# A change to a kernel

A Trainium2 kernel in Tile. Each change is traced through the code before it is run; then its result is given, and at the end why.

## The inputs

From the reference program:

~~~python
kernel_name = 'mk_xattn_seq_d2_seqx_r4_e4fad8'
~~~

The reference program's inputs, by name, type and shape:

~~~text
x: float32 [4, 512, 320]
ctx_2048: float32 [4, 512, 512]
fside_S_0: float32 [512]
L0_xattn_Wq: float32 [320, 320]
L0_xattn_Wk: float32 [320, 512]
L0_xattn_Wv: float32 [320, 512]
L0_xattn_Wk_ip: float32 [320, 512]
L0_xattn_Wv_ip: float32 [320, 512]
L0_xattn_Wo: float32 [320, 320]
L0_xattn_bo: float32 [320]
L1_xattn_W_q: float32 [320, 320]
L1_xattn_W_k: float32 [512, 320]
L1_xattn_W_v: float32 [512, 320]
L1_xattn_W_k_ip: float32 [512, 320]
L1_xattn_W_v_ip: float32 [512, 320]
L1_xattn_W_out: float32 [320, 320]
L1_xattn_b_out: float32 [320]
~~~

## The kernel

This version passes the check below.

~~~python
from contextlib import ExitStack
import concourse.bass as bass
import concourse.tile as tile
from concourse import mybir
from concourse.masks import make_identity
from concourse._compat import with_exitstack
F32 = mybir.dt.float32
FPR = mybir.dt.float32r
AF = mybir.ActivationFunctionType
ALU = mybir.AluOpType
AX = mybir.AxisListType
PSUM = bass.MemoryType.PSUM
DRAM = bass.MemoryType.DRAM
B, S, C, L, E = 4, 512, 320, 512, 512
H, HD = 20, 16
NTEXT0 = 77
NTEXT1 = 508
NIP = 4
CCH = [(0, 128), (128, 128), (256, 64)]
RATE = 0.8
GOFF = [0, 512, 896, 1152]
NEG = -1.0e30
def f32(ap):
    return ap.bitcast(F32)
@with_exitstack
def xattn_kernel(
    ctx: ExitStack,
    tc: tile.TileContext,
    xT,
    ctxT,
    txtT,
    ipT,
    wk,
    wkt,
    wv,
    wvt,
    wkip1,
    wvip1,
    wq0,
    wo0,
    wq1,
    wo1,
    bo,
    bout,
    mask,
    ind,
    bdm,
    rowm,
    outT,
):
    nc = tc.nc
    const = ctx.enter_context(tc.tile_pool(name="const", bufs=1))
    dram = ctx.enter_context(tc.tile_pool(name="dram", bufs=1, space=DRAM))
    kd = [dram.tile([B, 2, C, L], F32, name=f"kd{i}") for i in range(2)]
    qd = [dram.tile([B, 2, C, S], F32, name=f"qd{i}") for i in range(2)]
    vd = [dram.tile([B, 5 - i, 128, H * 32], F32, name=f"vd{i}") for i in range(2)]
    ghd = dram.tile([B, 128, 4, 512], F32, name="ghd")
    gld = dram.tile([B, 128, 1280], F32, name="gld")
    indd = dram.tile([2, 8, 4, L], F32, name="indd")
    ident = const.tile([128, 128], F32, name="ident")
    make_identity(nc, ident)
    n2st = const.tile([128, 32], F32, name="n2st")
    nc.gpsimd.memset(n2st, 0.0)
    nc.gpsimd.memset(n2st[:, 21:22], 4.0)
    def split(hi, lo, src, scale=None):
        if scale is None:
            nc.scalar.copy(hi, src)
            nc.vector.tensor_tensor(lo, src, f32(hi), ALU.subtract)
        else:
            nc.scalar.activation(hi, src, AF.Copy, scale=scale)
            nc.vector.scalar_tensor_tensor(lo, src, scale, f32(hi), ALU.mult, ALU.subtract)
    def mm3(ps, terms):
        n = 3 * len(terms)
        k = 0
        for ah, al, bh, bl in terms:
            for a, b in ((ah, bh), (ah, bl), (al, bh)):
                nc.tensor.matmul(ps, a, b, start=(k == 0), stop=(k == n - 1))
                k += 1
    wsd = dram.tile([3, 128, 2, 3, C], F32, name="wsd")
    bwd = dram.tile([B, 80, 2, C], F32, name="bwd")
    def spill(dst, b, r0, hi, lo, c0, c1):
        n = hi.shape[0]
        for t, a in enumerate((hi, lo)):
            nc.sync.dma_start(out=dst[b, t, r0 : r0 + n, c0:c1], in_=f32(a))
    kp = ctx.enter_context(tc.tile_pool(name="kp", bufs=1))
    qp = ctx.enter_context(tc.tile_pool(name="qp", bufs=3))
    vp = ctx.enter_context(tc.tile_pool(name="vp", bufs=2))
    pp0 = ctx.enter_context(tc.tile_pool(name="pp0", bufs=5))
    xp = ctx.enter_context(tc.tile_pool(name="xp", bufs=2))
    ap_ = ctx.enter_context(tc.tile_pool(name="ap", bufs=1))
    tp = ctx.enter_context(tc.tile_pool(name="tp", bufs=3))
    sm = ctx.enter_context(tc.tile_pool(name="sm", bufs=1))
    ndp = ctx.enter_context(tc.tile_pool(name="ndp", bufs=4, space=DRAM))
    pss = ctx.enter_context(tc.tile_pool(name="pss", bufs=2, space=PSUM))
    pst = ctx.enter_context(tc.tile_pool(name="pst", bufs=2, space=PSUM))
    psz = ctx.enter_context(tc.tile_pool(name="psz", bufs=2, space=PSUM))
    psx = ctx.enter_context(tc.tile_pool(name="psx", bufs=2, space=PSUM))
    kst = [kp.tile([104, 4, L], FPR, name=f"kst{i}") for i in range(2)]
    pre_ctx = ExitStack()
    pw = pre_ctx.enter_context(tc.tile_pool(name="pw", bufs=1))
    chp = pre_ctx.enter_context(tc.tile_pool(name="chp", bufs=5))
    stage = pre_ctx.enter_context(tc.tile_pool(name="stage", bufs=1))
    def ptile(shape, dt, nm):
        return pp0.tile(shape, dt, tag="P", name=nm)
    def hl(nm):
        eh = tp.tile([128, S], FPR, tag="eh", name="eh" + nm, bufs=2)
        el = tp.tile([128, S], FPR, tag="el", name="el" + nm, bufs=2)
        return eh, el
    def zt():
        return psz.tile([128, 512], F32, tag="z", name="z")
    def stage_rows(src, n, alloc=None):
        rows = src.shape[0]
        nk = (rows + 127) // 128
        raw = (alloc or ptile)([128, nk, n], F32, "raw")
        for k in range(0, nk, 2):
            r0, r1 = k * 128, min(rows, k * 128 + 256)
            nf = (r1 - r0) // 128
            if nf:
                nc.sync.dma_start(
                    out=raw[:, k : k + nf, :],
                    in_=src[r0 : r0 + nf * 128, :].rearrange("(k p) c -> p k c", p=128),
                )
            if r0 + nf * 128 < r1:
                w = r1 - r0 - nf * 128
                nc.sync.dma_start(out=raw[:w, k + nf, :], in_=src[r0 + nf * 128 : r1, :])
        return raw
    def load512(w, n, alloc, nm):
        hi = alloc([128, 4, n], FPR, nm + "h")
        lo = alloc([128, 4, n], FPR, nm + "l")
        for k in range(0, 4, 2):
            raw = stage_rows(w[k * 128 : k * 128 + 256, :], n)
            for i in range(2):
                split(hi[:, k + i, :], lo[:, k + i, :], raw[:, i, :])
        return hi, lo
    def pwtile(shape, dt, nm):
        return pw.tile(shape, dt, name=nm)
    def chunks(src, b, raw=None):
        out = []
        if raw is None:
            raw = stage_rows(src[:, b * 512 : (b + 1) * 512], 512, None if b == 0 else rawtile)
        for k in range((src.shape[0] + 127) // 128):
            h = chp.tile([128, 512], FPR, tag="ch", name="ch")
            l = chp.tile([128, 512], FPR, tag="cl", name="cl")
            w = min(128, src.shape[0] - k * 128)
            split(h[:w], l[:w], raw[:w, k, :])
            out.append((h, l))
        return out
    def rawtile(shape, dt, nm):
        return stage.tile(shape, dt, tag="raw", name="raw")
    marks = set()
    pst_ = {}
    rx0 = stage_rows(xT[:, 0:S], S)
    pst_["rq0"] = stage_rows(wq0, C)
    pst_["x0"] = chunks(xT, 0, rx0)
    def queries0(b):
        x = pst_.pop("x0") if b == 0 else chunks(xT, b)
        if b == 0:
            pst_["wq0h"] = pwtile([128, 3, C], FPR, "wq0h")
            pst_["wq0l"] = pwtile([128, 3, C], FPR, "wq0l")
            raw = pst_["rq0"]
            for k, (c0, cw) in enumerate(CCH):
                split(pst_["wq0h"][:cw, k, :], pst_["wq0l"][:cw, k, :], raw[:cw, k, :])
        wh, wl = pst_["wq0h"], pst_["wq0l"]
        for m, (c0, cw) in enumerate(CCH):
            ps = zt()
            mm3(
                ps[:cw, :],
                [
                    (wh[:kw, k, c0 : c0 + cw], wl[:kw, k, c0 : c0 + cw], x[k][0][:kw, :], x[k][1][:kw, :])
                    for k, (k0, kw) in enumerate(CCH)
                ],
            )
            eh, el = hl("q")
            split(eh[:cw, :], el[:cw, :], ps[:cw, :], scale=0.25)
            spill(qd[0], b, c0, eh[:cw, :], el[:cw, :], 0, 512)
            yield
    def text_load():
        pst_["wkt"] = load512(wkt, C, ptile, "wkt")
        pst_["tx"] = load512(txtT, 308, ptile, "tx")
    def text_keys():
        (wh, wl), (txh, txl) = pst_["wkt"], pst_["tx"]
        for m, (c0, cw) in enumerate(CCH):
            ps = zt()
            mm3(
                ps[:cw, :308],
                [(wh[:, k, c0 : c0 + cw], wl[:, k, c0 : c0 + cw], txh[:, k, :], txl[:, k, :]) for k in range(4)],
            )
            eh, el = hl("t")
            split(eh[:cw, :308], el[:cw, :308], ps[:cw, :308])
            for t, a in enumerate((eh, el)):
                nc.sync.dma_start(
                    out=kd[0][:, t, c0 : c0 + cw, 0:NTEXT0].rearrange("b c l -> c b l"),
                    in_=f32(a)[:cw, :308].rearrange("c (b l) -> c b l", b=B),
                )
            yield
    def text_values(wvth, wvtl):
        txh, txl = pst_["tx"]
        for b in range(B):
            ps = zt()
            ts = slice(b * NTEXT0, (b + 1) * NTEXT0)
            mm3(ps[:NTEXT0, :C], [(txh[:, k, ts], txl[:, k, ts], wvth[:, k, :], wvtl[:, k, :]) for k in range(4)])
            nc.scalar.copy(vt0[:NTEXT0, :, 0:16], ps[:NTEXT0, :C].rearrange("p (h d) -> p h d", d=HD))
            nc.sync.dma_start(out=vd[0][b, 4], in_=vt0.rearrange("p h d -> p (h d)"))
            yield
    def ipnorm():
        ipt = pw.tile([128, 4, 16], F32, name="ipt")
        nc.sync.dma_start(out=ipt, in_=ipT.rearrange("(k p) n -> p k n", p=128))
        ones = pw.tile([128, 128], F32, name="ones")
        nc.gpsimd.memset(ones, 1.0)
        sq = pw.tile([128, 4, 16], F32, name="sq")
        nc.vector.tensor_tensor(sq, ipt, ipt, ALU.mult)
        ps = zt()
        for k in range(4):
            nc.tensor.matmul(ps[:, :16], ones, sq[:, k, :], start=(k == 0), stop=(k == 3))
        nrm = pw.tile([128, 16], F32, name="nrm")
        nc.scalar.activation(nrm, ps[:, :16], AF.Sqrt)
        nc.vector.tensor_scalar(nrm, nrm, 1e-12, None, ALU.max)
        nc.vector.reciprocal(rip, nrm)
        pst_["ipt"] = ipt
    def weights_spill():
        for n, w in enumerate((wo0, wq1, wo1)):
            raw = stage_rows(w, C)
            for m, (c0, cw) in enumerate(CCH):
                eh, el = hl("w")
                split(eh[:cw, :C], el[:cw, :C], raw[:cw, m, :])
                nc.sync.dma_start(out=wsd[n, :cw, 0, m, :], in_=f32(eh)[:cw, :C])
                nc.sync.dma_start(out=wsd[n, :cw, 1, m, :], in_=f32(el)[:cw, :C])
    def iptok():
        ipt = pst_["ipt"]
        vipT = pw.tile([128, 3, 16], F32, name="vipT")
        kip = pw.tile([128, 2, 3, 16], FPR, name="kip")
        for n, w in enumerate((wvip1, wkip1)):
            wr = rawtile([128, 4, C], F32, "wip")
            nc.sync.dma_start(out=wr, in_=w.rearrange("(k p) c -> p k c", p=128))
            ps = zt()
            for k in range(4):
                nc.tensor.matmul(ps[:16, :C], ipt[:, k, :], wr[:, k, :], start=(k == 0), stop=(k == 3))
            pr = tp.tile([128, S], F32, tag="ts", name="pr")
            nc.scalar.copy(pr[:16, :C], ps[:16, :C])
            for m, (c0, cw) in enumerate(CCH):
                X = psx.tile([128, 512], F32, tag="x", name="x")
                nc.tensor.transpose(X[:cw, :16], pr[:16, c0 : c0 + cw], ident[:16, :16])
                if n == 0:
                    nc.scalar.copy(vipT[:cw, m, :], X[:cw, :16])
                else:
                    split(kip[:cw, 0, m, :], kip[:cw, 1, m, :], X[:cw, :16])
            yield
        for m, (c0, cw) in enumerate(CCH):
            for t in range(2):
                nc.sync.dma_start(
                    out=kd[1][:, t, c0 : c0 + cw, NTEXT1:L].rearrange("b c l -> c b l"),
                    in_=f32(kip)[:cw, t, m, :].rearrange("c (b l) -> c b l", b=B),
                )
        raw = stage_rows(wo1, C, rawtile)
        bdmt = pw.tile([128, 3, H], F32, name="bdmt")
        nc.sync.dma_start(out=bdmt, in_=bdm)
        for b in range(B):
            bd = pw.tile([128, 3, H, NIP], F32, name=f"bd{b % 2}", tag=f"bd{b % 2}")
            ps = zt()
            for m, (c0, cw) in enumerate(CCH):
                nc.vector.tensor_tensor(
                    bd[:cw, m],
                    bdmt[:cw, m, :].unsqueeze(2).to_broadcast([cw, H, NIP]),
                    vipT[:cw, m, b * 4 : b * 4 + 4].unsqueeze(1).to_broadcast([cw, H, NIP]),
                    ALU.mult,
                )
                nc.tensor.matmul(
                    ps[:80, :C],
                    bd[:cw, m].rearrange("p h n -> p (h n)"),
                    raw[:cw, m, :],
                    start=(m == 0),
                    stop=(m == 2),
                )
            eh, el = hl("b")
            split(eh[:80, :C], el[:80, :C], ps[:80, :C])
            nc.sync.dma_start(out=bwd[b, :, 0, :], in_=f32(eh)[:80, :C])
            nc.sync.dma_start(out=bwd[b, :, 1, :], in_=f32(el)[:80, :C])
            yield
    def values(b, c, lay, i):
        isl = slice(i * 128, i * 128 + 128)
        ps = zt()
        cs = slice(lay * C, lay * C + C)
        wvh, wvl = pst_["wv"]
        mm3(ps[:, :C], [(c[k][0][:, isl], c[k][1][:, isl], wvh[:, k, cs], wvl[:, k, cs]) for k in range(4)])
        vt = vt1[i % 2] if lay else (vt0a if i == 0 else vt0)
        src = ps[:, :C].rearrange("p (h d) -> p h d", d=HD)
        if lay == 0 and i == 0:
            nc.vector.tensor_scalar(vt[:, :, 0:16], src, rowmt, None, ALU.mult)
        else:
            nc.scalar.copy(vt[:, :, 0:16], src)
        nc.sync.dma_start(out=vd[lay][b, i], in_=vt.rearrange("p h d -> p (h d)"))
    def gram(b, c, i):
        isl = slice(i * 128, i * 128 + 128)
        ps = zt()
        mm3(ps, [(c[k][0][:, isl], c[k][1][:, isl], c[k][0], c[k][1]) for k in range(4)])
        eh, el = hl("g")
        nc.scalar.copy(eh, ps)
        w = 512 - 128 * i
        nc.vector.tensor_tensor(el[:, :w], ps[:, 512 - w :], f32(eh[:, 512 - w :]), ALU.subtract)
        if w > 128:
            nc.scalar.mul(el[:, 128:w], f32(el[:, 128:w]), 2.0)
        nc.sync.dma_start(out=ghd[b, :, i, :], in_=f32(eh))
        nc.sync.dma_start(out=gld[b, :, GOFF[i] : GOFF[i] + w], in_=f32(el[:, :w]))
        nc.vector.tensor_tensor(
            vt1[i % 2][:, :, 16:20],
            ps[:, 508:512].unsqueeze(1).to_broadcast([128, H, NIP]),
            rip[:, b * 4 : b * 4 + 4].unsqueeze(1).to_broadcast([128, H, NIP]),
            ALU.mult,
        )
    def pre(b):
        yield from queries0(b)
        if b == 0:
            pst_["wk"] = load512(wk, 640, pwtile, "wk")
            c = chunks(ctxT, 0)
            pst_["wv"] = load512(wv, 640, pwtile, "wv")
        else:
            c = chunks(ctxT, b)
        wkh, wkl = pst_["wk"]
        for m in range(5):
            ps = zt()
            sl = slice(m * 128, m * 128 + 128)
            mm3(ps, [(wkh[:, k, sl], wkl[:, k, sl], c[k][0], c[k][1]) for k in range(4)])
            eh, el = hl("k")
            split(eh, el, ps)
            if m < 4:
                parts = [(m // 2, (m % 2) * 128, 0, 128)]
            else:
                parts = [(0, 256, 0, 64), (1, 256, 64, 128)]
            for lay, c0, r0, r1 in parts:
                cs = (77, 512) if lay == 0 else (0, 508)
                spill(kd[lay], b, c0, eh[r0:r1, cs[0] : cs[1]], el[r0:r1, cs[0] : cs[1]], cs[0], cs[1])
            yield
        if b == 0:
            text_load()
        for i in range(4):
            values(b, c, 0, i)
            yield
        if b == 0:
            yield from text_keys()
            wvt2 = load512(wvt, C, ptile, "wvt")
            ipnorm()
            for i in range(2):
                gram(b, c, i)
                yield
                values(b, c, 1, i)
                yield
            yield from text_values(*wvt2)
            weights_spill()
        marks.add(b)
        for i in range(2 if b == 0 else 0, 4):
            gram(b, c, i)
            yield
            values(b, c, 1, i)
            yield
        if b == B - 1:
            yield from iptok()
    maskt = const.tile([128, 4], F32, name="maskt")
    nc.sync.dma_start(out=maskt, in_=mask)
    bot = const.tile([128, 3], F32, name="bot")
    boutt = const.tile([128, 3], F32, name="boutt")
    for m, (c0, cw) in enumerate(CCH):
        nc.sync.dma_start(out=bot[:cw, m : m + 1], in_=bo[c0 : c0 + cw, :])
        nc.sync.dma_start(out=boutt[:cw, m : m + 1], in_=bout[c0 : c0 + cw, :])
    nc.gpsimd.dma_start(out=indd, in_=ind)
    rowmt = pw.tile([128, 1], F32, name="rowmt")
    nc.sync.dma_start(out=rowmt, in_=rowm)
    vt0a = pw.tile([128, H, 32], F32, name="vt0a")
    vt0 = pw.tile([128, H, 32], F32, name="vt0")
    vt1 = [pw.tile([128, H, 32], F32, name=f"vt1{i}") for i in range(2)]
    rip = pw.tile([128, 16], F32, name="rip")
    for t in [vt0a, vt0] + vt1:
        nc.gpsimd.memset(t, 0.0)
    for t in [vt0a, vt0]:
        nc.gpsimd.memset(t[:, :, 16:17], 1.0)
    for t in vt1:
        nc.gpsimd.memset(t[:, :, 20:21], 1.0)
    for t in kst:
        nc.gpsimd.memset(f32(t), 0.0)
    nc.vector.tensor_scalar(vt0a[:, :, 16:17], vt0a[:, :, 16:17], rowmt, None, ALU.mult)
    units = {}
    bst = {}
    nload = [0]
    def load(u):
        lay, b, g = u
        st = units[u] = {}
        ks = st["k"] = kst[nload[0] % len(kst)]
        nload[0] += 1
        for t, x in enumerate((0, 0, 1)):
            for par in range(2):
                nc.sync.dma_start(
                    out=f32(ks)[32 * t + 16 * par : 32 * t + 16 * par + 16, par::2, :],
                    in_=kd[lay][b, x, 64 * g : 64 * g + 64, :].rearrange("(p h r) l -> h r p l", p=2, h=2)[par],
                )
        nc.sync.dma_start(out=f32(ks)[96:104, :, :], in_=indd[lay])
        q = st["q"] = qp.tile([104, 2, S], FPR, tag="q", name="q")
        for t, x in enumerate((0, 1, 0)):
            nc.sync.dma_start(
                out=f32(q)[32 * t : 32 * t + 32, :, :],
                in_=qd[lay][b, x, 64 * g : 64 * g + 64, :].rearrange("(p r) l -> r p l", p=2),
            )
        if lay == 1 and g == 0:
            bst["ai", b] = ap_.tile([128, 4, H, NIP], F32, tag="ai", name="ai", bufs=2)
        if lay == 0 and g == 0:
            x1 = bst["x1", b] = xp.tile([128, 3, S], F32, tag="x1", name="x1")
            nc.sync.dma_start(
                out=x1[:, 0:2, :], in_=xT[0:256, b * S : (b + 1) * S].rearrange("(k p) s -> p k s", p=128)
            )
            nc.sync.dma_start(out=x1[0:64, 2, :], in_=xT[256:320, b * S : (b + 1) * S])
    def stage_s(u):
        lay, b, g = u
        st = units[u]
        ks, q = st["k"], st["q"]
        nm = sm.tile([128, 2, 2, 2, 4], F32, tag="nm", name="nm", bufs=2)
        if lay == 1:
            nc.gpsimd.memset(nm[:, :, 1, :, :], NEG)
        for j in range(4):
            p, par = j // 2, j % 2
            for sc in range(4):
                ps = pss.tile([128, 512], F32, tag="s", name="s")
                nc.tensor.matmul(ps, q[0:96, p, sc * 128 : sc * 128 + 128], ks[0:96, j, :], start=True, stop=True)
                if lay == 0:
                    rng = ((0, 0, NTEXT0), (1, NTEXT0, L))
                else:
                    rng = ((0, 0, NTEXT1),)
                for ti, a, z in rng:
                    nc.vector.tensor_reduce(nm[:, par, ti, p, sc : sc + 1], ps[:, a:z], AX.X, ALU.max, negate=True)
                if lay == 1:
                    nc.vector.tensor_copy(bst["ai", b][:, sc, 4 * g + j, :], ps[:, NTEXT1:L])
                if (j, sc) != (3, 3):
                    yield
        nps = psx.tile([128, 512], F32, tag="x", name="x")
        nc.tensor.transpose(nps[0:32, 0:128], nm.rearrange("p a b c d -> p (a b c d)"), ident)
        nt = sm.tile([32, 2, 128], FPR, tag="nt", name="nt", bufs=2)
        split(nt[:, 0, :], nt[:, 1, :], nps[0:32, 0:128])
        nd = ndp.tile([32, 2, 128], F32, tag="nd", name="nd")
        nc.sync.dma_start(out=nd, in_=f32(nt))
        for x in range(2):
            nc.sync.dma_start(
                out=f32(q)[96 + 4 * x : 100 + 4 * x, :, :].rearrange("q p (c s) -> q (p c) s", s=128),
                in_=nd[:, x, :].rearrange("(q a) s -> q a s", q=4),
            )
        yield
    def stage_st(u):
        lay, b, g = u
        st = units[u]
        ks, q = st["k"], st["q"]
        v = st["v"] = vp.tile([128, 5, 128], F32, tag="v", name="v")
        nch = 5 - lay
        nc.sync.dma_start(
            out=v[:, 0:nch, :], in_=vd[lay][b, :, :, 128 * g : 128 * g + 128].rearrange("c p m -> p c m")
        )
        P = st["P"] = []
        for j in range(4):
            pt = (pp1 if lay else pp0).tile([128, 4, S], F32, tag="P", name="P")
            P.append(pt)
            for ch in range(4):
                ps = pst.tile([128, 512], F32, tag="st", name="st")
                nc.tensor.matmul(ps, ks[:, j, ch * 128 : ch * 128 + 128], q[:, j // 2, :], start=True, stop=True)
                nc.scalar.activation(pt[:, ch, :], ps, AF.Exp)
                if (j, ch) != (3, 3):
                    yield
        v = st["v"]
        T = psx.tile([128, 512], F32, tag="x", name="x")
        for ch in range(4):
            for j in range(4):
                nc.tensor.matmul(
                    T[32 * j : 32 * j + 32, :],
                    v[:, ch, 32 * j : 32 * j + 32],
                    P[j][:, ch, :],
                    start=(ch == 0),
                    stop=(ch == 3),
                )
        ts = st["ts"] = tp.tile([128, S], F32, tag="ts", name="ts")
        nc.scalar.copy(ts, T)
        if lay == 0:
            av0(u)
        yield
    def transposes(src):
        X = psx.tile([128, 512], F32, tag="x", name="x")
        for sc in range(4):
            nc.tensor.transpose(X[:, sc * 128 : sc * 128 + 128], src[:, sc * 128 : sc * 128 + 128], ident)
        return X.rearrange("p (c j d) -> p c j d", c=4, j=4)
    def av0(u):
        lay, b, g = u
        st = units.pop(u)
        v, P = st["v"], st["P"]
        T2 = psx.tile([128, 512], F32, tag="x", name="x")
        for j in range(4):
            nc.tensor.matmul(
                T2[32 * j : 32 * j + 32, :],
                v[0:NTEXT0, 4, 32 * j : 32 * j + 32],
                P[j][0:NTEXT0, 0, :],
                start=True,
                stop=True,
            )
        ts2 = tp.tile([128, S], F32, tag="ts", name="ts")
        nc.scalar.copy(ts2, T2)
        if g == 0:
            bst["a0", b] = ap_.tile([128, 4, C], F32, tag="a0", name="a0")
        dst = bst["a0", b][:, :, 64 * g : 64 * g + 64].rearrange("p c (j d) -> p c j d", d=HD)
        for k, t in enumerate((st["ts"], ts2)):
            X4 = transposes(t)
            rz = sm.tile([128, 4, 4, 1], F32, tag="rz", name="rz", bufs=2)
            nc.vector.reciprocal(rz, X4[:, :, :, 16:17])
            rzb = rz.to_broadcast([128, 4, 4, HD])
            if k:
                tmp = sm.tile([128, 4, 4, HD], F32, tag="tmp", name="tmp")
                nc.vector.tensor_tensor(tmp, X4[:, :, :, 0:16], rzb, ALU.mult)
                nc.gpsimd.tensor_tensor(dst, dst, tmp, ALU.add)
            else:
                nc.vector.tensor_tensor(dst, X4[:, :, :, 0:16], rzb, ALU.mult)
    def stage_z(u):
        lay, b, g = u
        st = units[u]
        P = st["P"]
        if g == 0:
            gh = gp.tile([128, 4, 512], FPR, tag="gh", name="gh")
            gl = gp.tile([128, 1280], FPR, tag="gl", name="gl")
            nc.sync.dma_start(out=f32(gh), in_=ghd[b])
            nc.sync.dma_start(out=f32(gl), in_=gld[b])
            bst["g"] = (gh, gl)
        gh, gl = bst["g"]
        Y = st["Y"] = []
        for j in range(4):
            d = P[j]
            ph = php.tile([128, 4, S], FPR, tag="ph", name="ph")
            nc.scalar.mul(ph, d, 0.5)
            for jj in range(4):
                nc.gpsimd.tensor_tensor(d[:, jj, :], d[:, jj, :], f32(ph)[:, jj, :], ALU.subtract)
            for jj in range(4):
                zp = psz.tile([128, 512], F32, tag="z", name="z")
                ops = [(gh[:, i, jj * 128 : jj * 128 + 128], i) for i in range(4)]
                ops += [(gl[:, GOFF[i] + (jj - i) * 128 : GOFF[i] + (jj - i) * 128 + 128], i) for i in range(jj + 1)]
                for k, (w, i) in enumerate(ops):
                    nc.tensor.matmul(zp, w, ph[:, i, :], start=(k == 0), stop=(k == len(ops) - 1))
                nc.vector.tensor_tensor(d[:, jj, :], zp, d[:, jj, :], ALU.mult)
                if jj == 3:
                    y = yp.tile([128, S], F32, tag="y", name="y")
                    Y.append(y)
                    nc.gpsimd.tensor_tensor(d[:, 0:2, :], d[:, 0:2, :], d[:, 2:4, :], ALU.add)
                    nc.vector.tensor_tensor(y, d[:, 0, :], d[:, 1, :], ALU.add)
                yield
    def fin1(u):
        lay, b, g = u
        st = units.pop(u)
        Y, ts = st["Y"], st["ts"]
        N = psx.tile([128, 512], F32, tag="x", name="x")
        for j in range(4):
            nc.tensor.matmul(N[32 * j : 32 * j + 32, :], n2st, Y[j], start=True, stop=True)
        nc.vector.tensor_tensor(ts, N, ts, ALU.add)
        X4 = transposes(ts)
        rz = sm.tile([128, 4, 4, 1], F32, tag="rz", name="rz", bufs=2)
        nc.vector.reciprocal(rz, X4[:, :, :, 20:21])
        if g == 0:
            bst["a1", b] = al_.tile([128, 4, C], F32, tag="a1", name="a1")
            bst["tt", b] = al_.tile([128, 4, H, 6], F32, tag="tt", name="tt")
        dst = bst["a1", b][:, :, 64 * g : 64 * g + 64].rearrange("p c (j d) -> p c j d", d=HD)
        nc.vector.tensor_tensor(dst, X4[:, :, :, 0:16], rz.to_broadcast([128, 4, 4, HD]), ALU.mult)
        nc.scalar.copy(bst["tt", b][:, :, 4 * g : 4 * g + 4, :], X4[:, :, :, 16:22])
    def transpose_a(A):
        ah = ptile([128, 3, S], FPR, "ah")
        al = ptile([128, 3, S], FPR, "al")
        for m, (c0, cw) in enumerate(CCH):
            X = psx.tile([128, 512], F32, tag="x", name="x")
            for sc in range(4):
                nc.tensor.transpose(X[:cw, sc * 128 : sc * 128 + 128], A[:, sc, c0 : c0 + cw], ident)
            split(ah[:cw, m, :], al[:cw, m, :], X[:cw, :])
        return ah, al
    def load_w(n):
        w = ptile([128, 2, 3, C], FPR, "w")
        nc.sync.dma_start(out=f32(w)[:, :, 0:2, :], in_=wsd[n, :, :, 0:2, :])
        nc.sync.dma_start(out=f32(w)[0:64, :, 2, :], in_=wsd[n, 0:64, :, 2, :])
        return w
    def proj(w, c0, cw, ah, al, extra=()):
        X = psx.tile([128, 512], F32, tag="x", name="x")
        mm3(
            X[:cw, :],
            [
                (w[:kw, 0, k, c0 : c0 + cw], w[:kw, 1, k, c0 : c0 + cw], ah[:kw, k, :], al[:kw, k, :])
                for k, (k0, kw) in enumerate(CCH)
            ]
            + list(extra),
        )
        return X
    def end0(b):
        x1 = bst["x1", b]
        w = load_w(0)
        ah, al = transpose_a(bst.pop(("a0", b)))
        for m, (c0, cw) in enumerate(CCH):
            X = proj(w, c0, cw, ah, al)
            nc.vector.scalar_tensor_tensor(
                x1[:cw, m, :], X[:cw, :], bot[:cw, m : m + 1], x1[:cw, m, :], ALU.add, ALU.add
            )
        w = load_w(1)
        xh = ptile([128, 3, S], FPR, "xh")
        xl = ptile([128, 3, S], FPR, "xl")
        split(xh[:, 0:2, :], xl[:, 0:2, :], x1[:, 0:2, :])
        split(xh[:64, 2, :], xl[:64, 2, :], x1[:64, 2, :])
        for m, (c0, cw) in enumerate(CCH):
            X = proj(w, c0, cw, xh, xl)
            eh, el = hl("q")
            split(eh[:cw, :], el[:cw, :], X[:cw, :], scale=0.25)
            spill(qd[1], b, c0, eh[:cw, :], el[:cw, :], 0, 512)
    def end1(b):
        tt, ai, x1 = bst.pop(("tt", b)), bst.pop(("ai", b)), bst.pop(("x1", b))
        g4, Z, n2 = tt[:, :, :, 0:4], tt[:, :, :, 4:5], tt[:, :, :, 5:6]
        w = load_w(2)
        bw = al_.tile([80, 2, C], FPR, tag="bw", name="bw")
        nc.sync.dma_start(out=f32(bw), in_=bwd[b])
        def small(nm, w=1):
            return sm.tile([128, 4, H, w], F32, tag=nm, name=nm)
        n2c, r, t = small("n2c"), small("r"), small("t")
        nc.vector.tensor_scalar(t, Z, 1e-12, None, ALU.mult)
        nc.vector.tensor_tensor(t, t, t, ALU.mult)
        nc.vector.tensor_tensor(n2c, n2, t, ALU.max)
        nc.scalar.activation(t, n2c, AF.Sqrt)
        nc.vector.reciprocal(r, t)
        nc.vector.tensor_tensor(t, n2c, r, ALU.mult)
        nc.vector.tensor_tensor(t, t, r, ALU.mult)
        nc.vector.tensor_scalar(t, t, -0.25, 0.75, ALU.mult, ALU.add)
        nc.vector.tensor_tensor(r, r, t, ALU.mult)
        f = small("f", NIP)
        nc.vector.tensor_tensor(f, g4, r.to_broadcast([128, 4, H, NIP]), ALU.mult)
        nc.vector.tensor_tensor(f, f, ai, ALU.add)
        nc.vector.tensor_reduce(t, f, AX.X, ALU.max)
        nc.vector.tensor_tensor(f, f, t.to_broadcast([128, 4, H, NIP]), ALU.subtract)
        nc.scalar.activation(f, f, AF.Exp)
        nc.vector.tensor_reduce(t, f, AX.X, ALU.add)
        nc.vector.reciprocal(r, t)
        nc.vector.tensor_tensor(
            r, r, maskt.unsqueeze(2).unsqueeze(3).to_broadcast([128, 4, H, 1]), ALU.mult
        )
        nc.vector.tensor_tensor(f, f, r.to_broadcast([128, 4, H, NIP]), ALU.mult)
        ah, al = transpose_a(bst.pop(("a1", b)))
        X = psx.tile([128, 512], F32, tag="x", name="x")
        for sc in range(4):
            nc.tensor.transpose(X[:80, sc * 128 : sc * 128 + 128], f[:, sc].rearrange("p h n -> p (h n)"), ident)
        pth, ptl = hl("p")
        split(pth[:80, :], ptl[:80, :], X[:80, :])
        for m, (c0, cw) in enumerate(CCH):
            cs = slice(c0, c0 + cw)
            X = proj(w, c0, cw, ah, al, [(bw[:, 0, cs], bw[:, 1, cs], pth[:80, :], ptl[:80, :])])
            o = tp.tile([128, S], F32, tag="ts", name="o")
            nc.vector.scalar_tensor_tensor(
                o[:cw, :], X[:cw, :], boutt[:cw, m : m + 1], x1[:cw, m, :], ALU.add, ALU.add
            )
            nc.sync.dma_start(out=outT[cs, b * S : (b + 1) * S], in_=o[:cw, :])
    u0 = [(0, b, g) for b in range(B) for g in range(5)]
    u1 = [(1, b, g) for b in range(B) for g in range(5)]
    def drain(*gens):
        live = list(gens)
        while live:
            for gen in list(live):
                if next(gen, "done") == "done":
                    live.remove(gen)
    def merge(base, plan, nsub=16):
        gens = []
        for item, a, z in plan:
            if callable(item):
                gens.append([iter(()), 0, a, a, item])
            else:
                gens.append([item, 16, a, z, None])
        done = [0] * len(gens)
        for i in range(nsub):
            if base is not None:
                next(base, None)
            for n, (gen, cnt, a, z, fn) in enumerate(gens):
                if fn is not None:
                    if i == a:
                        fn()
                    continue
                want = cnt if i >= z - 1 else max(0, (cnt * (i + 1 - a)) // (z - a))
                while done[n] < want:
                    next(gen, None)
                    done[n] += 1
    lead = 7
    gens = [pre(b) for b in range(B)]
    def chain():
        for gen in gens:
            yield from gen
    work = chain()
    def need(b):
        while b not in marks:
            next(work)
    def both(*gens, rate):
        live, acc = list(gens), 0.0
        while live:
            for gen in list(live):
                if next(gen, "done") == "done":
                    live.remove(gen)
            acc += rate
            while acc >= 1:
                next(work, None)
                acc -= 1
    need(0)
    load(u0[0])
    both(stage_s(u0[0]), rate=RATE)
    for m in range(lead):
        need(u0[m + 1][1])
        load(u0[m + 1])
        both(stage_s(u0[m + 1]), stage_st(u0[m]), rate=RATE)
        if u0[m][2] == 4:
            end0(u0[m][1])
    for _ in work:
        pass
    pre_ctx.close()
    kp1 = ctx.enter_context(tc.tile_pool(name="kp1", bufs=1))
    gp = ctx.enter_context(tc.tile_pool(name="gp", bufs=1))
    pp1 = ctx.enter_context(tc.tile_pool(name="pp1", bufs=5))
    php = ctx.enter_context(tc.tile_pool(name="php", bufs=2))
    yp = ctx.enter_context(tc.tile_pool(name="yp", bufs=4))
    al_ = ctx.enter_context(tc.tile_pool(name="al", bufs=1))
    k3 = kp1.tile([104, 4, L], FPR, name="kst2")
    nc.gpsimd.memset(f32(k3), 0.0)
    kst.append(k3)
    nload[0] = 2 if nload[0] % 2 == 0 else 4
    load(u1[0])
    drain(stage_s(u1[0]), stage_st(u0[lead]))
    load(u0[lead + 1])
    drain(stage_s(u0[lead + 1]), stage_st(u1[0]))
    for n in range(20):
        m = n + lead + 1
        plan = []
        if n > 0:
            plan.append((lambda n=n: fin1(u1[n - 1]), 3, 3))
            if u1[n - 1][2] == 4:
                plan.append((lambda n=n: end1(u1[n - 1][1]), 9, 9))
        if m < 20:
            plan.append((stage_st(u0[m]), 0, 8))
            if u0[m][2] == 4:
                plan.append((lambda m=m: end0(u0[m][1]), 10, 10))
        if m < 20:
            load(u1[n + 1])
            plan.append((stage_s(u1[n + 1]), 0, 6))
            nxt = u0[m + 1] if m + 1 < 20 else u1[n + 2]
            plan.append((lambda u=nxt: load(u), 0, 0))
            plan.append((stage_s(nxt), 6, 14))
            plan.append((stage_st(u1[n + 1]), 9, 16))
        elif n + 1 < 20:
            if n + 2 < 20:
                load(u1[n + 2])
                plan.append((stage_s(u1[n + 2]), 0, 16))
            plan.append((stage_st(u1[n + 1]), 0, 15))
        merge(stage_z(u1[n]), plan)
    fin1(u1[19])
    end1(3)
def _host(inputs):
    import numpy as np
    i = {k: np.asarray(v) for k, v in inputs.items()}
    def t(a):
        return np.ascontiguousarray(a)
    c = i["ctx_2048"]
    k0 = i["L0_xattn_Wk_ip"].T
    k1 = i["L1_xattn_W_k"]
    ind = np.zeros((2, 2, 2, 2, 4, L), np.float32)
    for j in range(4):
        for lay, n in ((0, NTEXT0), (1, NTEXT1)):
            ind[lay, :, j % 2, 0, j, :n] = 1.0
            ind[lay, :, j % 2, 1, j, n:] = 1.0
    bdm = np.zeros((128, 3, H), np.float32)
    for ch in range(C):
        bdm[ch % 128, ch // 128, ch // HD] = 1.0
    rowm = np.ones((128, 1), np.float32)
    rowm[:NTEXT0] = 0.0
    return {
        "xT": t(i["x"].reshape(B * S, C).T),
        "ctxT": t(c.reshape(B * L, E).T),
        "txtT": t(c[:, :NTEXT0].reshape(B * NTEXT0, E).T),
        "ipT": t(c[:, NTEXT1:].reshape(B * NIP, E).T),
        "wk": t(np.concatenate([k0[:, :256], k1[:, :256], k0[:, 256:], k1[:, 256:]], axis=1)),
        "wkt": t(i["L0_xattn_Wk"].T),
        "wv": t(np.concatenate([i["L0_xattn_Wv_ip"].T, i["L1_xattn_W_v"]], axis=1)),
        "wvt": t(i["L0_xattn_Wv"].T),
        "wkip1": t(i["L1_xattn_W_k_ip"]),
        "wvip1": t(i["L1_xattn_W_v_ip"]),
        "wq0": t(i["L0_xattn_Wq"].T),
        "wo0": t(i["L0_xattn_Wo"].T),
        "wq1": t(i["L1_xattn_W_q"]),
        "wo1": t(i["L1_xattn_W_out"]),
        "bo": t(i["L0_xattn_bo"].reshape(C, 1)),
        "bout": t(i["L1_xattn_b_out"].reshape(C, 1)),
        "mask": t(i["fside_S_0"].reshape(4, 128).T),
        "ind": ind.reshape(2, 8, 4, L),
        "bdm": bdm,
        "rowm": rowm,
    }
def kernel(**inputs):
    import numpy as np
    import concourse.bacc as bacc
    from concourse.bass_utils import run_bass_kernel_spmd
    nc = bacc.Bacc("TRN2", target_bir_lowering=False, num_devices=1)
    arrays, args = {}, []
    for name, a in _host(inputs).items():
        arrays[f"in_{name}"] = a
        args.append(nc.dram_tensor(f"in_{name}", a.shape, F32, kind="ExternalInput").ap())
    args.append(nc.dram_tensor("out_0", (C, B * S), F32, kind="ExternalOutput").ap())
    with tile.TileContext(nc) as tc:
        xattn_kernel(tc, *args)
    r = run_bass_kernel_spmd(nc, [arrays], core_ids=[0])
    out = r.results[0]["out_0"]
    return np.ascontiguousarray(out.T).reshape(B, S, C)
~~~

## The check

Each version is built for the chip and then run in the instruction-level simulator with its race detector on. The run must end, and the outputs must be finite and agree with the reference within bounds. A version can fail by a data race, a semaphore race, a deadlock, NaN or inf, wrong values, a read of memory that it has not written, or a refusal by the build. The simulator fills memory that was never written with NaN and refuses most reads of bytes that still belong to an earlier tile. Tile gives a tile its slot at its first write; tiles of one tag take their slots in the order in which the code first writes them, while other ready work may be reordered; a deadlock over slots is found when the kernel is built.

## Change 1, to the kernel above

~~~diff
--- before.py
+++ after.py
@@ -18,10 +18,25 @@
 NIP = 4
 CCH = [(0, 128), (128, 128), (256, 64)]
 RATE = 0.8
+LAG = 3
+W = {
+    "fin": (3, 3),
+    "e1": (9, 9),
+    "e0": (10, 10),
+    "ld": (9, 9),
+    "st0": (1, 9),
+    "s0": (6, 14),
+    "s1": (0, 5),
+    "st1": (9, 16),
+    "s2": (0, 12),
+    "st2": (2, 16),
+}
 GOFF = [0, 512, 896, 1152]
 NEG = -1.0e30
 def f32(ap):
     return ap.bitcast(F32)
+def i32(ap):
+    return ap.bitcast(mybir.dt.int32)
 @with_exitstack
 def xattn_kernel(
     ctx: ExitStack,
@@ -69,6 +84,13 @@
         else:
             nc.scalar.activation(hi, src, AF.Copy, scale=scale)
             nc.vector.scalar_tensor_tensor(lo, src, scale, f32(hi), ALU.mult, ALU.subtract)
+    def rsqrt(r, x, t, scale):
+        nc.vector.tensor_scalar(i32(t), i32(x), 1, None, ALU.logical_shift_right)
+        nc.vector.tensor_scalar(i32(r), i32(t), -1, 0x5F3759DF, ALU.mult, ALU.add)
+        for k in (1.0, 1.0, scale):
+            nc.vector.tensor_tensor(t, r, r, ALU.mult)
+            nc.vector.scalar_tensor_tensor(t, t, -0.5 * k, x, ALU.mult, ALU.mult)
+            nc.vector.scalar_tensor_tensor(r, t, 1.5 * k, r, ALU.add, ALU.mult)
     def mm3(ps, terms):
         n = 3 * len(terms)
         k = 0
@@ -212,10 +234,10 @@
         ps = zt()
         for k in range(4):
             nc.tensor.matmul(ps[:, :16], ones, sq[:, k, :], start=(k == 0), stop=(k == 3))
-        nrm = pw.tile([128, 16], F32, name="nrm")
-        nc.scalar.activation(nrm, ps[:, :16], AF.Sqrt)
-        nc.vector.tensor_scalar(nrm, nrm, 1e-12, None, ALU.max)
-        nc.vector.reciprocal(rip, nrm)
+        ss = pw.tile([128, 16], F32, name="ss")
+        nt = pw.tile([128, 16], F32, name="nt16")
+        nc.vector.tensor_scalar(ss, ps[:, :16], 1e-24, None, ALU.max)
+        rsqrt(rip, ss, nt, 1.0)
         pst_["ipt"] = ipt
     def weights_spill():
         for n, w in enumerate((wo0, wq1, wo1)):
@@ -379,6 +401,8 @@
     nc.vector.tensor_scalar(vt0a[:, :, 16:17], vt0a[:, :, 16:17], rowmt, None, ALU.mult)
     units = {}
     bst = {}
+    lastpe = {}
+    trail = []
     nload = [0]
     def load(u):
         lay, b, g = u
@@ -417,7 +441,9 @@
             p, par = j // 2, j % 2
             for sc in range(4):
                 ps = pss.tile([128, 512], F32, tag="s", name="s")
-                nc.tensor.matmul(ps, q[0:96, p, sc * 128 : sc * 128 + 128], ks[0:96, j, :], start=True, stop=True)
+                lastpe["s", u] = nc.tensor.matmul(
+                    ps, q[0:96, p, sc * 128 : sc * 128 + 128], ks[0:96, j, :], start=True, stop=True
+                )
                 if lay == 0:
                     rng = ((0, 0, NTEXT0), (1, NTEXT0, L))
                 else:
@@ -455,7 +481,9 @@
             P.append(pt)
             for ch in range(4):
                 ps = pst.tile([128, 512], F32, tag="st", name="st")
-                nc.tensor.matmul(ps, ks[:, j, ch * 128 : ch * 128 + 128], q[:, j // 2, :], start=True, stop=True)
+                lastpe["st", u] = nc.tensor.matmul(
+                    ps, ks[:, j, ch * 128 : ch * 128 + 128], q[:, j // 2, :], start=True, stop=True
+                )
                 nc.scalar.activation(pt[:, ch, :], ps, AF.Exp)
                 if (j, ch) != (3, 3):
                     yield
@@ -549,35 +577,53 @@
             nc.tensor.matmul(N[32 * j : 32 * j + 32, :], n2st, Y[j], start=True, stop=True)
         nc.vector.tensor_tensor(ts, N, ts, ALU.add)
         X4 = transposes(ts)
+        def small(nm, w=1):
+            return sm.tile([128, 4, 4, w], F32, tag=nm, name=nm, bufs=2)
+        if g == 0:
+            bst["a1", b] = al_.tile([128, 4, C], F32, tag="a1", name="a1")
+            bst["pip", b] = al_.tile([128, 4, H, NIP], F32, tag="pip", name="pip")
+        tt = small("tt", 6)
+        nc.scalar.copy(tt, X4[:, :, :, 16:22])
         rz = sm.tile([128, 4, 4, 1], F32, tag="rz", name="rz", bufs=2)
         nc.vector.reciprocal(rz, X4[:, :, :, 20:21])
-        if g == 0:
-            bst["a1", b] = al_.tile([128, 4, C], F32, tag="a1", name="a1")
-            bst["tt", b] = al_.tile([128, 4, H, 6], F32, tag="tt", name="tt")
         dst = bst["a1", b][:, :, 64 * g : 64 * g + 64].rearrange("p c (j d) -> p c j d", d=HD)
         nc.vector.tensor_tensor(dst, X4[:, :, :, 0:16], rz.to_broadcast([128, 4, 4, HD]), ALU.mult)
-        nc.scalar.copy(bst["tt", b][:, :, 4 * g : 4 * g + 4, :], X4[:, :, :, 16:22])
-    def transpose_a(A):
-        ah = ptile([128, 3, S], FPR, "ah")
-        al = ptile([128, 3, S], FPR, "al")
-        for m, (c0, cw) in enumerate(CCH):
+        g4, Z, n2 = tt[:, :, :, 0:4], tt[:, :, :, 4:5], tt[:, :, :, 5:6]
+        n2c, r, t = small("n2c"), small("r"), small("t")
+        nc.vector.scalar_tensor_tensor(t, Z, 1e-24, Z, ALU.mult, ALU.mult)
+        nc.vector.tensor_tensor(n2c, n2, t, ALU.max)
+        rsqrt(r, n2c, t, 0.5)
+        f = small("f", NIP)
+        nc.vector.tensor_tensor(f, g4, r.to_broadcast([128, 4, 4, NIP]), ALU.mult)
+        nc.vector.tensor_tensor(f, f, bst["ai", b][:, :, 4 * g : 4 * g + 4, :], ALU.add)
+        nc.vector.tensor_reduce(t, f, AX.X, ALU.max)
+        nc.vector.tensor_tensor(f, f, t.to_broadcast([128, 4, 4, NIP]), ALU.subtract)
+        nc.scalar.activation(f, f, AF.Exp)
+        nc.vector.tensor_reduce(t, f, AX.X, ALU.add)
+        nc.vector.reciprocal(r, t)
+        nc.vector.tensor_tensor(r, r, maskt.unsqueeze(2).unsqueeze(3).to_broadcast([128, 4, 4, 1]), ALU.mult)
+        nc.vector.tensor_tensor(
+            bst["pip", b][:, :, 4 * g : 4 * g + 4, :], f, r.to_broadcast([128, 4, 4, NIP]), ALU.mult
+        )
+    def transpose_a(A, chunks_, ah, al):
+        for m in chunks_:
+            c0, cw = CCH[m]
             X = psx.tile([128, 512], F32, tag="x", name="x")
             for sc in range(4):
                 nc.tensor.transpose(X[:cw, sc * 128 : sc * 128 + 128], A[:, sc, c0 : c0 + cw], ident)
             split(ah[:cw, m, :], al[:cw, m, :], X[:cw, :])
-        return ah, al
     def load_w(n):
         w = ptile([128, 2, 3, C], FPR, "w")
         nc.sync.dma_start(out=f32(w)[:, :, 0:2, :], in_=wsd[n, :, :, 0:2, :])
         nc.sync.dma_start(out=f32(w)[0:64, :, 2, :], in_=wsd[n, 0:64, :, 2, :])
         return w
-    def proj(w, c0, cw, ah, al, extra=()):
+    def proj(w, c0, cw, ah, al, ks=(0, 1, 2), extra=()):
         X = psx.tile([128, 512], F32, tag="x", name="x")
         mm3(
             X[:cw, :],
             [
-                (w[:kw, 0, k, c0 : c0 + cw], w[:kw, 1, k, c0 : c0 + cw], ah[:kw, k, :], al[:kw, k, :])
-                for k, (k0, kw) in enumerate(CCH)
+                (w[: CCH[k][1], 0, k, c0 : c0 + cw], w[: CCH[k][1], 1, k, c0 : c0 + cw], ah[: CCH[k][1], k, :], al[: CCH[k][1], k, :])
+                for k in ks
             ]
             + list(extra),
         )
@@ -585,7 +631,9 @@
     def end0(b):
         x1 = bst["x1", b]
         w = load_w(0)
-        ah, al = transpose_a(bst.pop(("a0", b)))
+        ah = ptile([128, 3, S], FPR, "ah")
+        al = ptile([128, 3, S], FPR, "al")
+        transpose_a(bst.pop(("a0", b)), (0, 1, 2), ah, al)
         for m, (c0, cw) in enumerate(CCH):
             X = proj(w, c0, cw, ah, al)
             nc.vector.scalar_tensor_tensor(
@@ -601,50 +649,32 @@
             eh, el = hl("q")
             split(eh[:cw, :], el[:cw, :], X[:cw, :], scale=0.25)
             spill(qd[1], b, c0, eh[:cw, :], el[:cw, :], 0, 512)
+    def end1a(b):
+        x1 = bst["x1", b]
+        w = bst["w", b] = load_w(2)
+        bw = bst["bw", b] = al_.tile([80, 2, C], FPR, tag="bw", name="bw")
+        nc.sync.dma_start(out=f32(bw), in_=bwd[b])
+        ah = bst["ah", b] = ptile([128, 3, S], FPR, "ah")
+        al = bst["al", b] = ptile([128, 3, S], FPR, "al")
+        transpose_a(bst["a1", b], (0, 1), ah, al)
+        for m, (c0, cw) in enumerate(CCH):
+            X = proj(w, c0, cw, ah, al, (0, 1))
+            nc.vector.scalar_tensor_tensor(
+                x1[:cw, m, :], X[:cw, :], boutt[:cw, m : m + 1], x1[:cw, m, :], ALU.add, ALU.add
+            )
     def end1(b):
-        tt, ai, x1 = bst.pop(("tt", b)), bst.pop(("ai", b)), bst.pop(("x1", b))
-        g4, Z, n2 = tt[:, :, :, 0:4], tt[:, :, :, 4:5], tt[:, :, :, 5:6]
-        w = load_w(2)
-        bw = al_.tile([80, 2, C], FPR, tag="bw", name="bw")
-        nc.sync.dma_start(out=f32(bw), in_=bwd[b])
-        def small(nm, w=1):
-            return sm.tile([128, 4, H, w], F32, tag=nm, name=nm)
-        n2c, r, t = small("n2c"), small("r"), small("t")
-        nc.vector.tensor_scalar(t, Z, 1e-12, None, ALU.mult)
-        nc.vector.tensor_tensor(t, t, t, ALU.mult)
-        nc.vector.tensor_tensor(n2c, n2, t, ALU.max)
-        nc.scalar.activation(t, n2c, AF.Sqrt)
-        nc.vector.reciprocal(r, t)
-        nc.vector.tensor_tensor(t, n2c, r, ALU.mult)
-        nc.vector.tensor_tensor(t, t, r, ALU.mult)
-        nc.vector.tensor_scalar(t, t, -0.25, 0.75, ALU.mult, ALU.add)
-        nc.vector.tensor_tensor(r, r, t, ALU.mult)
-        f = small("f", NIP)
-        nc.vector.tensor_tensor(f, g4, r.to_broadcast([128, 4, H, NIP]), ALU.mult)
-        nc.vector.tensor_tensor(f, f, ai, ALU.add)
-        nc.vector.tensor_reduce(t, f, AX.X, ALU.max)
-        nc.vector.tensor_tensor(f, f, t.to_broadcast([128, 4, H, NIP]), ALU.subtract)
-        nc.scalar.activation(f, f, AF.Exp)
-        nc.vector.tensor_reduce(t, f, AX.X, ALU.add)
-        nc.vector.reciprocal(r, t)
-        nc.vector.tensor_tensor(
-            r, r, maskt.unsqueeze(2).unsqueeze(3).to_broadcast([128, 4, H, 1]), ALU.mult
-        )
-        nc.vector.tensor_tensor(f, f, r.to_broadcast([128, 4, H, NIP]), ALU.mult)
-        ah, al = transpose_a(bst.pop(("a1", b)))
+        pip, x1, w, bw, ah, al = (bst.pop((k, b)) for k in ("pip", "x1", "w", "bw", "ah", "al"))
+        transpose_a(bst.pop(("a1", b)), (2,), ah, al)
         X = psx.tile([128, 512], F32, tag="x", name="x")
         for sc in range(4):
-            nc.tensor.transpose(X[:80, sc * 128 : sc * 128 + 128], f[:, sc].rearrange("p h n -> p (h n)"), ident)
+            nc.tensor.transpose(X[:80, sc * 128 : sc * 128 + 128], pip[:, sc].rearrange("p h n -> p (h n)"), ident)
         pth, ptl = hl("p")
         split(pth[:80, :], ptl[:80, :], X[:80, :])
         for m, (c0, cw) in enumerate(CCH):
             cs = slice(c0, c0 + cw)
-            X = proj(w, c0, cw, ah, al, [(bw[:, 0, cs], bw[:, 1, cs], pth[:80, :], ptl[:80, :])])
-            o = tp.tile([128, S], F32, tag="ts", name="o")
-            nc.vector.scalar_tensor_tensor(
-                o[:cw, :], X[:cw, :], boutt[:cw, m : m + 1], x1[:cw, m, :], ALU.add, ALU.add
-            )
-            nc.sync.dma_start(out=outT[cs, b * S : (b + 1) * S], in_=o[:cw, :])
+            X = proj(w, c0, cw, ah, al, (2,), [(bw[:, 0, cs], bw[:, 1, cs], pth[:80, :], ptl[:80, :])])
+            nc.vector.tensor_tensor(x1[:cw, m, :], X[:cw, :], x1[:cw, m, :], ALU.add)
+            nc.sync.dma_start(out=outT[cs, b * S : (b + 1) * S], in_=x1[:cw, m, :])
     u0 = [(0, b, g) for b in range(B) for g in range(5)]
     u1 = [(1, b, g) for b in range(B) for g in range(5)]
     def drain(*gens):
@@ -663,7 +693,11 @@
         done = [0] * len(gens)
         for i in range(nsub):
             if base is not None:
-                next(base, None)
+                with ExitStack() as es:
+                    if i >= LAG:
+                        for ins in trail[-LAG].values():
+                            es.enter_context(tc.issue_after(ins.ins))
+                    next(base, None)
             for n, (gen, cnt, a, z, fn) in enumerate(gens):
                 if fn is not None:
                     if i == a:
@@ -673,7 +707,10 @@
                 while done[n] < want:
                     next(gen, None)
                     done[n] += 1
-    lead = 7
+            trail.append(dict(lastpe))
+            lastpe.clear()
+    lead = 5
+    loaded = set()
     gens = [pre(b) for b in range(B)]
     def chain():
         for gen in gens:
@@ -699,8 +736,9 @@
         need(u0[m + 1][1])
         load(u0[m + 1])
         both(stage_s(u0[m + 1]), stage_st(u0[m]), rate=RATE)
-        if u0[m][2] == 4:
-            end0(u0[m][1])
+    end0(0)
+    load(u1[0])
+    both(stage_s(u1[0]), stage_st(u0[lead]), rate=RATE)
     for _ in work:
         pass
     pre_ctx.close()
@@ -712,35 +750,44 @@
     al_ = ctx.enter_context(tc.tile_pool(name="al", bufs=1))
     k3 = kp1.tile([104, 4, L], FPR, name="kst2")
     nc.gpsimd.memset(f32(k3), 0.0)
-    kst.append(k3)
-    nload[0] = 2 if nload[0] % 2 == 0 else 4
-    load(u1[0])
-    drain(stage_s(u1[0]), stage_st(u0[lead]))
+    kst[:] = [k3, kst[1], kst[0]]
+    nload[0] = 0
     load(u0[lead + 1])
     drain(stage_s(u0[lead + 1]), stage_st(u1[0]))
+    load(u1[1])
     for n in range(20):
         m = n + lead + 1
         plan = []
         if n > 0:
-            plan.append((lambda n=n: fin1(u1[n - 1]), 3, 3))
-            if u1[n - 1][2] == 4:
-                plan.append((lambda n=n: end1(u1[n - 1][1]), 9, 9))
+            prev = u1[n - 1]
+            plan.append((lambda u=prev: fin1(u), *W["fin"]))
+            if prev[2] == 4:
+                plan.append((lambda b=prev[1]: (end1a(b), end1(b)), *W["e1"]))
+            if prev == (1, B - 1, 3):
+                plan.append((lambda b=prev[1]: end1a(b), *W["e1"]))
         if m < 20:
-            plan.append((stage_st(u0[m]), 0, 8))
+            plan.append((stage_st(u0[m]), *W["st0"]))
             if u0[m][2] == 4:
-                plan.append((lambda m=m: end0(u0[m][1]), 10, 10))
-        if m < 20:
-            load(u1[n + 1])
-            plan.append((stage_s(u1[n + 1]), 0, 6))
-            nxt = u0[m + 1] if m + 1 < 20 else u1[n + 2]
-            plan.append((lambda u=nxt: load(u), 0, 0))
-            plan.append((stage_s(nxt), 6, 14))
-            plan.append((stage_st(u1[n + 1]), 9, 16))
+                plan.append((lambda b=u0[m][1]: end0(b), *W["e0"]))
+            if m + 1 < 20:
+                plan.append((lambda u=u0[m + 1]: load(u), 0, 0))
+                plan.append((stage_s(u0[m + 1]), *W["s0"]))
+            if n + 2 < 20:
+                plan.append((lambda u=u1[n + 2]: load(u), *W["ld"]))
+            plan.append((stage_s(u1[n + 1]), *W["s1"]))
+            plan.append((stage_st(u1[n + 1]), *W["st1"]))
         elif n + 1 < 20:
-            if n + 2 < 20:
+            if n + 3 < 20:
+                plan.append((lambda u=u1[n + 3]: load(u), *(W["ld"] if m == 20 else (0, 0))))
+            if m == 20:
                 load(u1[n + 2])
-                plan.append((stage_s(u1[n + 2]), 0, 16))
-            plan.append((stage_st(u1[n + 1]), 0, 15))
+                plan.append((stage_s(u1[n + 1]), *W["s1"]))
+                plan.append((stage_s(u1[n + 2]), *W["s0"]))
+                plan.append((stage_st(u1[n + 1]), *W["st1"]))
+            else:
+                if n + 2 < 20:
+                    plan.append((stage_s(u1[n + 2]), *W["s2"]))
+                plan.append((stage_st(u1[n + 1]), *W["st2"]))
         merge(stage_z(u1[n]), plan)
     fin1(u1[19])
     end1(3)
@@ -794,7 +841,7 @@
         arrays[f"in_{name}"] = a
         args.append(nc.dram_tensor(f"in_{name}", a.shape, F32, kind="ExternalInput").ap())
     args.append(nc.dram_tensor("out_0", (C, B * S), F32, kind="ExternalOutput").ap())
-    with tile.TileContext(nc) as tc:
+    with tile.TileContext(nc, schedule_with_timeline_sim=True) as tc:
         xattn_kernel(tc, *args)
     r = run_bass_kernel_spmd(nc, [arrays], core_ids=[0])
     out = r.results[0]["out_0"]
~~~

### Trace

1. Hunks in order.
- Constants `LAG`, `W` and an `i32` view are added.
- `rsqrt` is added: VectorE shift, integer affine, three Newton steps.
- `ipnorm` uses `rsqrt`, with new `pw` tiles `ss` and `nt16`.
- `lastpe` and `trail` record matmuls in `stage_s` and `stage_st`.
- `fin1` does the per-group IP softmax, with `sm` tags `tt`, `n2c`, `r`, `t`, `f` (bufs=2) and `al_` tag `pip`.
- `transpose_a` and `proj` take chunk lists. `end1` splits into `end1a` and `end1`, accumulating in `x1`.
- `merge` wraps the base step in `issue_after`.
- `lead` goes from 7 to 5. `load(u1[0])` and its `stage_s` move before the pool close.
- `kst` is reordered and `nload[0] = 0`. The plan uses windows from `W`, and `load(u1[n + 2])` moves to sub-step 9.
- `TileContext` gets a keyword.

2. `rsqrt` arithmetic. Shifting `i32(x)` by 1 is a bit operation and exact by the Trainium skill's page on DVE raw-bit mode. The affine `-1 * t + 0x5F3759DF` runs in fp32 and is exact only below 2^24, so the seed is off by at most some hundreds of units in the last bits. A Newton step is `t = r*r; t = t*(-0.5k)*x; r = (t + 1.5k)*r`. With k=1 it gives r(1.5 - 0.5xr²); with k=0.5 last it gives half of 1/sqrt(x). The old code multiplied by `-0.25 * t + 0.75`, which is 0.5 at t=1. The scales match. At x=1e-24, r is 1e12 and r² is 1e24, both finite. `1e-24 * Z * Z` equals the old `(1e-12 Z)²`. This closes.

3. `fin1`. `tt` copies X4 columns 16:22, so g4 is 0:4, Z is 4 (column 20) and n2 is 5 (column 21, where `n2st[:, 21:22]` holds 4.0). `bst["ai", b]` columns 4g..4g+3 were written by `stage_s` of the same unit. `pip` is filled over five groups before `end1` reads it. The small tags shrink from H=20 to 4 heads with two buffers, so no space sum is needed.

4. `load(u1[0])` now precedes `for _ in work: pass`, yet `iptok` writes `kd[1][..., NTEXT1:L]` only at the end of `pre(3)`. Are those bytes written in time? The yields are: pre(0) 3+5+4+3+4+4+4 = 27; pre(1) and pre(2) 3+5+4+8 = 20 each; pre(3) 20+2+4 = 26; total 93. `need(0)` takes 24. Each `both` runs 17 rounds at 0.8, so 13 steps. The first call and m=0..4 make six calls, 78 steps. 24+78 = 102, above 93. The work is exhausted before `load(u1[0])`, and `end0(0)` has written `qd[1][0]`. This closes by count.

5. `kst` rotation. Before the close, u0[0..5] alternate k0,k1,..., so u0[5] is in k1 and u1[0] in k0. The list becomes [k3, k1, k0]. `load(u0[6])` takes k3 and `load(u1[1])` takes k1, after u0[5] has finished. At n=0, i=0, `load(u0[7])` takes k0, where u1[0] is done. At i=9, `load(u1[2])` takes k3. `st0` is (1, 9), so `i >= z - 1` is met at i=8 and all 16 steps of `stage_st(u0[6])` are issued. At n=1, u0[8] takes k1, whose u1[1] ended at i=15 of n=0, and u1[3] takes k0 at i=9. The rotation repeats. `q` holds at most three units. No overwrite.

6. `x1` has two slots. `load(u0[10])` comes at n=3 while x1(0) lives until `end1(0)` at n=5. Nothing in `end1(0)` reads x1(2), and `end0(2)` is at n=8. The waiting DMA can be passed by other ready work, so no cycle shows.

7. `qd[1]` is another data dependency of `load(u1[...])`. Its writer is `end0(b)` through `spill(qd[1], b, ...)`; its reader is `in_=qd[lay][b, x, 64 * g : 64 * g + 64, :]` in `load`. With `lead = 5`, m = n+6.
- b=0: written before the loop, read afterwards.
- b=1: `end0(1)` is planned when `u0[m][2] == 4`, m=9, so n=3, at `W["e0"]` = (10, 10). The first reader is u1[5] = (1, 1, 0), loaded by `plan.append((lambda u=u1[n + 2]: load(u), *W["ld"]))` at n+2=5, so also n=3, at `W["ld"]` = (9, 9).

8. Is sub-step 9 really before 10? `merge` runs `for i in range(nsub)` and calls `fn()` only when `i == a`. The load runs at i=9 and `end0(1)` at i=10. Could another call have written `qd[1][1]`? The only writer of `qd[1]` is in `end0`; `queries0` spills to `qd[0]`. Earlier calls cover only b=0, in another index of the DRAM tile. So the three DMAs of `load(u1[5])` into `f32(q)[32 * t : 32 * t + 32]` read DRAM that nothing has written. Tile derives dependencies from the order of the code, so `end0(1)`'s spill becomes a later write that waits for this read, not its producer.

9. Does the old plan have the same order? There m = n+8, so `end0(1)` came at n=1 and `load(u1[5])` at n=4. The fault is new. It repeats at n=8: u1[10] at i=9, `end0(2)` at i=10, and at n=13 with u1[15] and `end0(3)`.

10. Remaining places. Each `trail[-LAG]` entry lies three sub-steps back, so the NoSync edges point backwards in program order. With `st2` = (2, 16), P for j=1 is first needed near i=5, after `stage_z` ended j=0 at i=3; j=2 near i=9, after i=7. The five `pp1` slots suffice. `end1a(3)` at n=19 reads `a1` chunks 0 and 1, columns 0..255, which groups 0..3 wrote by `fin1(u1[18])` at i=3. Chunk 2 and `pip` come after `fin1(u1[19])`. The `TileContext` keyword and `issue_after` on `ins.ins` rest on unseen lines.

11. Weighing. One certain fault stands: the read of `qd[1][1]` before any write, on every schedule, because the dependency itself is inverted. The never-written DRAM holds NaN, so NaN is the neighbouring way to report it. The root and first event is the read of memory not yet written. The access is ordered against the later write, so no race is expected. The forecast is a failure by a read of unwritten memory at n=3.

Verdict before the run: it reads memory that it has not written, or goes out of bounds (chance of passing: 4 in 100).

### Result

The version produced NaN or inf.

~~~text
NonfiniteError: qd1_63 has 32768 nan elements, 100%
~~~

## Trying a fix

Steps 7 to 9 found this: `qd1_63` is `qd[1]`, and 32768 = 64 × 512 is one `load` slice, wholly unwritten. The repair must put `end0(b)` before the load at n=3, 8 and 13; moving `"ld"` to 10 does so without moving compute.

~~~diff
--- before.py
+++ after.py
@@ -24,5 +24,5 @@
     "e1": (9, 9),
     "e0": (10, 10),
-    "ld": (9, 9),
+    "ld": (10, 10),
     "st0": (1, 9),
     "s0": (6, 14),
~~~

At sub-step 10 both callables run, and `merge` takes them in plan order: `end0` is appended before the load, so the `qd[1][b]` spill comes first for b = 1, 2 and 3. The `kst` and `qp` holders due for reuse are finished by sub-step 8 or earlier, and each load still precedes its `stage_s`. No space total changes. What remains is a numerical or scheduling fault hidden behind the NaN, which seems the smaller risk. Chance of passing: 88 in 100.

The patched version passed the check.

The pass confirms the order: at sub-step 10 `end0` is taken before the load in n=3, 8 and 13, so the load's reads now depend on the spill. That cures the fault, though the patched version was not run on a chip. Every load under `W["ld"]` is traced one sub-step later, though only the three with g=0 needed it. The order within sub-step 10 rests on `plan`'s append order.

## Why change 1 failed

The rule, a producer must be traced before its consumer, comes from how Tile orders work: it derives dependencies from code order, so a read traced first never waits for a later write. The check's text adds that memory never written holds NaN. Before the change a distance of three passes of the loop over n kept `end0(1)` ahead. By the code, a chip would read whatever that DRAM held before in place of group 0's queries of batches 1 to 3 (not run).

The trace in hindsight. The forecast named the right fault, but its label was wrong: it gave a read of unwritten memory, and the check reported NaN or inf, which step 11 had named as the neighbouring report of the same event. Steps 7 and 8 decided it, and step 9 rightly adds n=8 and n=13. Recounted: 24 + 78 = 102 against 93 work steps in step 4; n=1 against n=4 in step 9. The patched version keeps every other changed line, so its pass settles, in the simulator and for its inputs, the doubts on `rsqrt`, the `kst` rotation, the `x1` slots and the slots of `pp1`. Step 10 left `issue_after` and the `TileContext` keyword to unseen lines; the pass shows that the build takes them and that the outputs stay within bounds with them.

To carry over. When a change moves a read or its writer in a hand-made software pipeline, or alters the lead between them, find for each block of bytes the pass, the sub-step and the place in the plan of both, and check that the writer is traced before the first read.
